# A change to a kernel

A Trainium2 kernel in raw Bass. Each change is traced through the code before it is run; then its result is given, and at the end why.

## The inputs

From the reference program:

~~~python
kernel_name = 'mk_xattn_ffn_d1_seqx_r4_f5fc03'
~~~

The reference program's inputs, by name, type and shape:

~~~text
x: float32 [8, 256, 512]
ctx_2048: float32 [8, 256, 512]
L0_xattn_Wi: float32 [1536, 16]
L0_xattn_bi: float32 [16]
L0_xattn_Wf: float32 [1536, 16]
L0_xattn_bf: float32 [16]
L0_xattn_ln_scale: float32 [512]
L0_ffn_gate_up_packed: int32 [2816, 64]
L0_ffn_gate_up_scales: float16 [4, 2816]
L0_ffn_down_packed: int32 [512, 176]
L0_ffn_down_scales: float16 [11, 512]
~~~

## The kernel

This version passes the check below. Parts that the changes do not touch are left out, as marked.

~~~python
from contextlib import ExitStack
import concourse.bass as bass
from concourse import mybir
F32 = mybir.dt.float32
F16 = mybir.dt.float16
I32 = mybir.dt.int32
ALU = mybir.AluOpType
ACT = mybir.ActivationFunctionType
AX = mybir.AxisListType
P = 128
B, S, E, NH = 8, 256, 512, 16
DH = E // NH
PAIRS = B // 2
TT = 2 * S // P
KT = E // P
HG = P // DH
I = 1408
FT = I // P
# ... lines 19 to 24 stand in the diff
EPS = 1e-6
FP4_SCALE = 16384.0
SIGN_MASK = 0x80008000 - (1 << 32)
MAGN_MASK = 0x0E000E00
VAR_MAX = 1e38
RSQRT_START = float(0x5F3759DF)
PARTS = ((0, 1), (2,), (3,))
GROWS = DH + NH
SPARE = 19
TURNS = (*range(KT, 2 * KT), *range(KT))
SCORES_AT = [1, 3, 5, 7, 9, 11, 13, 15]
EXPS = {h - 2: u for u, h in enumerate(SCORES_AT) if u}
# ... lines 37 to 42 stand in the diff
DN_PREP = {6: range(4), 7: range(4, 8), 8: range(8, FT)}
SPREAD = {SCORES_AT[1] + 3: 2, SCORES_AT[3] + 3: 3}
class Chain:
    def __init__(self, eng, sem):
        self.eng, self.sem, self.per, self.n, self.base = eng, sem, None, 0, 0
    def start(self, p):
        if self.per is None and self.n:
            self.per = self.n
        self.base = 0 if self.per is None else p * self.per
        self.n = 0
    def inc(self, ins):
        ins.then_inc(self.sem, 1)
        self.n += 1
    def wait(self):
        self.eng.wait_ge(self.sem, self.base + self.n)
    def link(self, ins):
        self.inc(ins)
        self.wait()
def xattn_ffn(nc, x, ctx, Wi, bi, Wf, bf, ln_scale, gu_packed, gu_scales, dn_packed, dn_scales, out):
# ... lines 62 to 64 left out
    negm_dram = nc.dram_tensor("negm_dram", (2 * NH, S), F32, kind="Internal").ap()
    es = ExitStack()
    with es:
        def sb(name, shape, dt=F32):
            return es.enter_context(nc.sbuf_tensor(name, shape, dt))
        def sem(name):
            return es.enter_context(nc.semaphore(name))
        ident = sb("ident", [P, P])
        ident16 = sb("ident16", [P, P], F16)
        neghalf = sb("neghalf", [P, TT])
        bias_col = sb("bias_col", [GROWS, 1])
        ln_row = sb("ln_row", [P, E])
        w_gate = sb("w_gate", [P, 3 * KT, GROWS])
        gu_val = sb("gu_val", [P, GU, KT, P], F16)
        w_down = sb("w_down", [P, FT, E])
        gu_scale = sb("gu_scale", [P, KT * GU])
        dn_scale = sb("dn_scale", [P, FT * KT])
        sc_raw = sb("sc_raw", [KT * GU, P], F16)
        dsc_raw = sb("dsc_raw", [FT * KT, P], F16)
        x_sb = sb("x_sb", [P, TT, E])
        x_res = sb("x_res", [P, TT, E])
        ctx_sb = sb("ctx_sb", [P, TT, E])
        tok = sb("tok", [P, TT, NH, DH + 1])
        xT = sb("xT", [P, 2 * KT, TT * P])
# ... lines 89 to 95 stand in the diff
        hT = sb("hT", [P, FT, TT * P])
        gates = negm[0:NH, 0].rearrange("q h s -> q (h s)").rearrange("q (g s) -> q g s", g=2)
        am = negm[0:NH, 1].rearrange("q h s -> q (h s)").rearrange("q (g s) -> q g s", g=2)
        lf = negm[0:NH, 2:4].rearrange("q u h s -> q (u h s)").rearrange("q (g s) -> q g s", g=4)
        nm = sb("nm", [NH, TT * P])
        aT = sb("aT", [P, 2, 2 * NH])
        floor = sb("floor", [P, 2, 2, NH])
        bst = sb("bst", [P, 2, TT, 6])
        mv = sb("mv", [P, 2, TT, 2])
        vv = sb("vv", [P, 2, TT])
        rs = sb("rs", [P, 2, TT])
        rk = sb("rk", [P, TT])
        vmean = sb("vmean", [P, 2, TT * NH])
        hn = sb("hn", [P, 4, TT * NH])
        hr = sb("hr", [P, TT * NH])
        ssq = sb("ssq", [P, TT])
        ms = sb("ms", [P, TT])
        yr = sb("yr", [P, TT])
# ... lines 114 to 128 left out
        yn = tok[:].rearrange("p a b c -> p a (b c)")[:, :, 0:E]
        osq = dmat[:].rearrange("p a b c d -> p (a b c d)")[:, 0:TT * E].rearrange(
            "p (g d) -> p g d", d=DH)
        pf = es.enter_context(nc.psum_tensor("pf", [P, 4, 512], F32))
        pq = es.enter_context(nc.psum_tensor("pq", [P, 3, 512], F32))
        po = es.enter_context(nc.psum_tensor("po", [P, 512], F32))
        pm = pq[:, 2]
# ... lines 136 to 139 left out
        def bank(q, h, g):
            if spare(q, h):
                return pq[:, g] if g < 3 else po[:]
# ... lines 143 to 145 left out
        def bank_y(p, n):
            if isinstance(p, int) and p == 0:
                return pq[:, n % 2]
            return pq[:, 2] if n % 2 == 0 else po[:]
# ... lines 150 to 158 left out
        const_ready = sem("const_ready")
# ... lines 160 to 178 left out
        v_ready = sem("v_ready")
# ... lines 180 to 183 left out
        gT_done = sem("gT_done")
        absf_ready = sem("absf_ready")
        softp_ready = sem("softp_ready")
        nm_ready = sem("nm_ready")
        am_ready = sem("am_ready")
        back_done = sem("back_done")
        aT_ready = sem("aT_ready")
# ... lines 191 to 196 stand in the diff
        pv_done = sem("pv_done")
        o_read = sem("o_read")
        osq_ready = sem("osq_ready")
        oscaled = sem("oscaled")
        hvar_ready = sem("hvar_ready")
        ols_ready = sem("ols_ready")
        x1_ready = sem("x1_ready")
# ... lines 204 to 210 left out
        t_ready = sem("t_ready")
        tsum_ready = sem("tsum_ready")
        acc_ready = sem("acc_ready")
# ... lines 214 to 218 left out
        ms_ready = sem("ms_ready")
        yr_ready = sem("yr_ready")
        o_ready = sem("o_ready")
        def take_wait(eng):
            eng.sem_inc(waits_taken, 1)
        block = es.enter_context(nc.Block())
        @block.sync
# ... lines 226 to 231 stand in the diff
                sp.dma_start(ctx_sb[:], ctx_pairs[p]).then_inc(s_ctx, 16)
            def load_xg(p, q):
                if q is not None:
                    sp.wait_ge(acc_ready, 4 * FT * q + 4 * FT)
                elif p > 0:
                    sp.wait_ge(dn32_ready, 4 * KT)
                sp.dma_start(xg, x_pairs[p]).then_inc(s_xg, 16)
            def load_x(p):
                sp.dma_start(x_sb[:], x_pairs[p]).then_inc(s_x, 16)
            def keep_residual(q):
                sp.wait_ge(yn_ready, q + 1)
                take_wait(sp)
                sp.wait_ge(x1_ready, 4 * q + 4)
                take_wait(sp)
                sp.dma_start(x_res[:], x_sb[:]).then_inc(s_res, 16)
                sp.wait_ge(s_res, 16 * q + 16)
                take_wait(sp)
            def spread_negm(p):
                sp.wait_ge(nm_ready, p + 1)
                take_wait(sp)
                sp.wait_ge(am_ready, 2 * p + 2)
                take_wait(sp)
                if not (isinstance(p, int) and p == 0):
                    sp.wait_ge(exp_done, UNITS * p)
                sp.dma_start(negm_dram.rearrange("(b h) s -> h b s", b=2),
                             nm[:].rearrange("h (b s) -> h b s", b=2)).then_inc(s_nm, 16)
                sp.wait_ge(s_nm, 16 * p + 16)
                take_wait(sp)
                load_units(range(1))
                sp.wait_ge(back_done, p + 1)
                take_wait(sp)
                load_units(range(1, 4))
            def late_negm(p):
                for u in range(4, UNITS):
                    sp.wait_ge(exp_done, UNITS * p + u - 3)
                    load_units((u,))
            def load_units(units):
                for u in units:
                    hg, b = u // 2, u % 2
                    r = b * NH + hg * HG
                    sp.dma_start(negm[:, u % 4].rearrange("q h s -> q (h s)"),
                                 negm_dram[r:r + HG, :].rearrange("h s -> (h s)").partition_broadcast(P)
                                 ).then_inc(s_negm[u % 4], 16)
            def store(q, tiles):
                for tt in tiles:
                    sp.wait_ge(o_ready, TT * (q + 1) + tt + 1)
                    sp.dma_start(out_pairs[q][:, tt], x_res[:, tt]).then_inc(s_out, 16)
                if tt == TT - 1:
                    sp.wait_ge(s_out, 16 * TT * q + 16 * TT)
                    take_wait(sp)
            def iteration(p, q, n):
                if q is not None:
# ... lines 284 to 293 stand in the diff
                if n is not None:
                    spread_negm(n)
                if q is not None:
                    store(q, range(2, TT))
            load_xg(0, None)
            load_ctx(0)
            for i, w in enumerate((Wi, Wf)):
                sp.dma_start(w_gate[:, :, i * DH:i * DH + NH], w.rearrange("(k q) h -> q k h", q=P)
                             ).then_inc(s_const, 16)
            for i, v in enumerate((bi, bf)):
                sp.dma_start(bias_col[i * DH:i * DH + NH], v.rearrange("(h o) -> h o", o=1)
# ... lines 305 to 318 left out
        def _(pool):
            def setup():
                pool.memset(ident[:], 0.0).then_inc(const_ready, 1)
                pool.wait_ge(const_ready, 1)
                pool.affine_select(out=ident[:], in_=ident[:], compare_op=ALU.not_equal, fill=1.0, base=0,
                                   pattern=[[-1, P]], channel_multiplier=1).then_inc(const_ready, 1)
                pool.wait_ge(const_ready, 2)
                pool.tensor_copy(ident16[:], ident[:]).then_inc(const_ready, 1)
                pool.memset(neghalf[:], -0.5).then_inc(const_ready, 1)
# ... lines 328 to 334 stand in the diff
            def centre_v(p):
                pool.wait_ge(vmean_ready, p + 1)
                pool.wait_ge(s_ctx, 16 * p + 16)
                if not (isinstance(p, int) and p == 0):
                    pool.wait_ge(pv_done, UNITS * p)
                for tt in range(TT):
                    m = vmean[:, 1, tt * NH:(tt + 1) * NH].unsqueeze(2).to_broadcast([P, NH, DH])
                    pool.tensor_tensor(v_sb[:, tt, :, 0:DH],
                                       ctx_sb[:, tt].rearrange("q (h d) -> q h d", d=DH), m, ALU.add
                                       ).then_inc(v_ready, 1)
# ... lines 345 to 355 stand in the diff
                for tt in range(TT):
                    pool.wait_ge(osq_ready, 2 * p + 1 + tt // 2)
                    o = tok[:, tt, :, 0:DH]
                    pool.tensor_tensor(o, o, ln_row[:].rearrange("q (h d) -> q h d", d=DH), ALU.mult
                                       ).then_inc(ols_ready, 1)
                pool.wait_ge(s_x, 16 * p + 16)
                for tt in range(TT):
                    pool.wait_ge(oscaled, TT * p + tt + 1)
                    xt = x_sb[:, tt].rearrange("q (h d) -> q h d", d=DH)
                    pool.tensor_tensor(xt, xt, tok[:, tt, :, 0:DH], ALU.add).then_inc(x1_ready, 1)
# ... lines 366 to 368 left out
            def sum_t(q, h):
                pool.wait_ge(t_ready, 4 * FT * q + 2 * h + 2)
                t = ffn[:, 2 * (h % 2)]
                pool.tensor_tensor(t, t, ffn[:, 2 * (h % 2) + 1], ALU.add).then_inc(tsum_ready, 1)
            def gated(q, j):
                pool.wait_ge(acc_ready, 4 * FT * q + 4 * j + 4)
                pool.wait_ge(gg_ready, FT * q + j + 1)
                pool.tensor_tensor(hT[:, j], ffn[:, 6 + j % 2], th[:, j % 2], ALU.mult
                                   ).then_inc(h_ready, 1)
            def down(q, part):
                pool.wait_ge(ms_ready, 3 * q + part + 1)
                c = slice(PARTS[part][0], PARTS[part][-1] + 1)
# ... lines 381 to 425 left out
        @block.scalar
        def _(act):
            chain = Chain(act, act_g)
            def read_xT(p, half):
                for m in range(half * KT, half * KT + KT):
                    n = TURNS[m]
# ... lines 432 to 438 stand in the diff
                act.wait_ge(absf_ready, p + 1)
                chain.link(act.activation(lf[:, 1], lf[:, 0], ACT.Exp, scale=-1.0))
                act.activation(lf[:, 2], lf[:, 1], ACT.Ln, bias=1.0).then_inc(softp_ready, 1)
            def floors(p):
                act.wait_ge(aT_ready, p + 1)
                if not (isinstance(p, int) and p == 0):
                    act.wait_ge(hvar_ready, p)
# ... lines 446 to 451 stand in the diff
                act.wait_ge(aT_ready, p + 1)
                if u >= 2:
                    act.wait_ge(pv_done, UNITS * p + u - 1)
                elif not (isinstance(p, int) and p == 0):
# ... lines 456 to 466 stand in the diff
                act.wait_ge(pv_done, UNITS * p + u + 1)
                act.activation(tok[:, 2 * b:2 * b + 2, hg * HG:(hg + 1) * HG, :].rearrange(
                                   "q c h d -> q c (h d)"),
# ... lines 470 to 476 stand in the diff
                               ).then_inc(osq_ready, 1)
            def read_yT(p):
                for n in range(KT):
                    act.wait_ge(yT_done, KT * p + n + 1)
                    if n == 0 and not (isinstance(p, int) and p == 0):
                        act.wait_ge(pu_done, 8 * FT * p)
                    act.activation(yT[:, 0, n], bank_y(p, n), ACT.Copy).then_inc(yh_ready, 1)
            def scale_t(q, h):
                o = h // 2 + h % 2 * FT
                if h >= 2:
                    act.wait_ge(acc_ready, 4 * FT * q + 2 * h - 3)
                for g in range(2):
                    act.wait_ge(pu_done, 8 * FT * q + 4 * h + g + 1)
                    act.activation(ffn[:, 2 * (h % 2) + g], bank(q, h, g), ACT.Copy,
                                   scale=gu_scale[:, g * GU + o:g * GU + o + 1]).then_inc(t_ready, 1)
            def tanh(q, j):
                act.wait_ge(acc_ready, 4 * FT * q + 4 * j + 2)
# ... lines 494 to 524 left out
            def iteration(p, q, n):
                for h in range(GU):
                    if q is not None:
                        scale_t(q, h)
                    elif h % 2 == 0 and h > 0:
# ... lines 530 to 573 left out
            iteration(None, PAIRS - 1, None)
        @block.tensor
        def _(pe):
            def turn_x(p, half):
                first = isinstance(p, int) and p <= 1
                for m in range(half * KT, half * KT + KT):
                    n = TURNS[m]
# ... lines 581 to 587 stand in the diff
                        pe.wait_ge(xn_ready, p + 1)
                    if m >= 2:
                        pe.wait_ge(xT_read, 2 * KT * p + m - 1)
                    for tt in range(TT):
                        c = slice((n % KT) * P, (n % KT + 1) * P)
                        src = xg[:, tt, c] if n < KT else ctx_sb[:, tt, c]
                        last = pe.transpose(pq[:, m % 2, tt * P:(tt + 1) * P], src, ident[:])
                    last.then_inc(xT_done, 1)
            def gate_sums(p):
# ... lines 597 to 599 left out
                elif not (isinstance(p, int) and p == 1):
                    pe.wait_ge(yh_ready, KT * p)
                    pe.wait_ge(yl_ready, KT * p)
                for k in range(2 * KT):
                    last = pe.matmul(pm[0:GROWS, :], w_gate[:, k], xT[:, k], start=(k == 0), stop=(k == 2 * KT - 1))
                last.then_inc(g_done, 1)
            def turn_back(p):
                pe.wait_ge(am_ready, 2 * p + 2)
                take_wait(pe)
                for w in range(2):
                    for c in range(2):
                        for b in range(2):
# ... lines 612 to 632 stand in the diff
                    pe.wait_ge(acc_ready, 4 * FT * q + 2)
                if u == 0:
                    pe.wait_ge(v_ready, TT * p + TT)
                if u > 0:
                    pe.wait_ge(o_read, UNITS * p + u)
# ... lines 638 to 657 stand in the diff
                    if n >= 2:
                        pe.wait_ge(yh_ready, KT * p + n - 1)
                        pe.wait_ge(yl_ready, KT * p + n - 1)
                    for tt in range(TT):
                        last = pe.transpose(bank_y(p, n)[:, tt * P:(tt + 1) * P],
                                            yn[:, tt, n * P:(n + 1) * P], ident[:])
                    last.then_inc(yT_done, 1)
            def ffn_up(q, h):
                if h == 0:
                    pe.wait_ge(yh_ready, KT * q + KT)
                    pe.wait_ge(yl_ready, KT * q + KT)
# ... lines 669 to 679 stand in the diff
                        pass
                    elif prev < 0 or spare(q, prev) != spare(q, h):
                        pe.wait_ge(o_ready, TT * q + g + 1)
                    elif g < 2:
                        pe.wait_ge(t_ready, 4 * FT * q + 2 * prev + 1 + g)
                    else:
                        pe.wait_ge(acc_ready, 4 * FT * q + 2 * prev - 1 + g)
                    for part in range(2):
                        last = pe.matmul(bank(q, h, g), gu_val[:, h // 2 + h % 2 * FT, g], yT[:, part, g],
                                         start=(part == 0), stop=(part == 1))
                    last.then_inc(pu_done, 1)
            def down(q, tt, js):
                if tt == 0 and js[0] == 0:
                    pe.wait_ge(t_ready, 4 * FT * (q + 1) - 2)
                if tt == 2 and js[0] == 0:
                    pe.wait_ge(acc_ready, 4 * FT * (q + 1) - 2)
                for j in js:
                    if tt == 0:
                        pe.wait_ge(h_ready, FT * q + j + 1)
                    last = pe.matmul(pf[:, tt], hT[:, j, tt * P:(tt + 1) * P], w_down[:, j],
                                     start=(j == 0), stop=(j == FT - 1))
                if js[-1] == FT - 1:
                    last.then_inc(dn_done, 1)
            def prepare(j):
                if j == 0:
                    pe.wait_ge(const_ready, 6)
# ... lines 706 to 709 left out
                for n in GU_PREP.get(j, ()):
# ... lines 711 to 715 left out
                    for o in range(2):
                        for g in range(KT):
                            k = (o * KT + g) * P
                            last = pe.transpose(
# ... lines 720 to 722 left out
                    last.then_inc(gut_done, 1)
                for n in DN_PREP.get(j, ()):
# ... lines 725 to 729 left out
                    for o in range(KT):
                        last = pe.transpose(
                            pf[:, n % 4, o * P:(o + 1) * P],
                            dn_f32[:, o, n * P:(n + 1) * P],
                            ident[:])
                    last.then_inc(dnt_done, 1)
            def iteration(p, q, n):
                for h in range(GU):
                    if q is not None:
                        ffn_up(q, h)
                    elif h % 2 == 0 and h > 0:
                        prepare(h // 2)
                    if p is not None:
                        if q is None and h in VALUES and VALUES[h] + 1 < UNITS:
                            scores(p, q, VALUES[h] + 1)
                        if h in VALUES:
                            values(p, q, VALUES[h])
                        if h in SCORES and (q is not None or SCORES[h] == 0):
                            scores(p, q, SCORES[h])
                if q is not None:
                    down(q, 0, range(FT))
                    down(q, 1, range(FT))
                    down(q, 2, range(5))
                if n is not None:
                    turn_x(n, 0)
                if p is not None and q is not None:
                    turn_y(p)
                if n is not None:
# ... lines 758 to 770 left out
            pe.wait_ge(const_ready, 6)
# ... lines 772 to 783 left out
        def _(dve):
            g1, g2, po_steps = Chain(dve, dve_g1), Chain(dve, dve_g2), Chain(dve, dve_p)
            def stats(chain, src, k, tt):
                chain.link(dve.bn_stats(bst[:, k, tt], src))
                take_wait(dve)
                chain.inc(dve.bn_aggr(mv[:, k, tt], bst[:, k, tt]))
            def norm1_sums(p):
# ... lines 791 to 794 left out
                g1.wait()
                dve.tensor_scalar(vv[:, 0], mv[:, 0, :, 1], EPS_LN, None, ALU.add).then_inc(var1_ready, 1)
            def norm1(p):
                dve.wait_ge(rstd1_ready, p + 1)
                for tt in range(TT):
                    last = dve.tensor_scalar(xg[:, tt], xg[:, tt], mv[:, 0, tt, 0:1], rs[:, 0, tt:tt + 1],
                                             ALU.subtract, ALU.mult)
                last.then_inc(xn_ready, 1)
            def v_means(p):
                dve.wait_ge(s_ctx, 16 * p + 16)
                g1.link(dve.tensor_reduce(vmean[:, 0], ctx_sb[:].rearrange("q t (h d) -> q (t h) d", d=DH),
                                       AX.X, ALU.add))
                dve.tensor_scalar(vmean[:, 1], vmean[:, 0], -1.0 / DH, None, ALU.mult).then_inc(vmean_ready, 1)
# ... lines 808 to 816 stand in the diff
            def gate_rows(p):
                g2.start(p)
                dve.wait_ge(g_done, p + 1)
                if isinstance(p, int) and p == 0:
                    dve.wait_ge(s_const, 16 * 7)
                f = slice(DH, DH + NH)
                g2.link(dve.tensor_scalar(gates[:, 1], pm[f, :], bias_col[f], None, ALU.add))
                dve.scalar_tensor_tensor(lf[:, 0], gates[:, 1], -1.0, gates[:, 1], ALU.mult, ALU.max
                                         ).then_inc(absf_ready, 1)
                g2.link(dve.tensor_scalar(gates[:, 0], pm[0:NH, :], bias_col[0:NH], None, ALU.add))
            def scans(p):
                dve.wait_ge(softp_ready, p + 1)
                g2.link(dve.scalar_tensor_tensor(lf[:, 3], gates[:, 1], 0.0, lf[:, 2], ALU.min, ALU.subtract))
                batches = slice(0, S), slice(S, 2 * S)
                for b in batches:
                    g2.inc(dve.tensor_tensor_scan(lf[:, 1, b], lf[:, 3, b], lf[:, 3, b], 0.0, ALU.add, ALU.min))
                g2.wait()
                ins = dve.tensor_tensor(am[:, 0], gates[:, 0], lf[:, 1], ALU.subtract)
                ins.then_inc(am_ready, 1)
                dve.wait_ge(am_ready, 2 * p + 1)
                for b in batches:
                    g2.inc(dve.tensor_tensor_scan(lf[:, 2, b], am[:, 0, b], am[:, 0, b], -3.0e38,
                                                  ALU.max, ALU.max))
                g2.wait()
# ... lines 841 to 846 stand in the diff
                dve.wait_ge(back_done, p + 1)
                dve.tensor_copy(aT[:].rearrange("q c n -> q (c n)"), pm[:, 0:4 * NH]).then_inc(aT_ready, 1)
            def products(p, u, blks):
# ... lines 850 to 864 stand in the diff
                                       ALU.max))
                link(dve.tensor_scalar(hn[:, 1], hn[:, 1], EPS, None, ALU.add))
                link(dve.tensor_tensor(hn[:, 2], hn[:, 1], hn[:, 1], ALU.mult))
                dve.wait_ge(osq_ready, 2 * p + 2)
                link(dve.tensor_reduce(hn[:, 0], osq, AX.X, ALU.add))
                link(dve.tensor_scalar(hn[:, 1], hn[:, 0], 1.0 / DH, None, ALU.mult))
                dve.scalar_tensor_tensor(hn[:, 3], hn[:, 2], EPS, hn[:, 1], ALU.mult, ALU.add
# ... lines 872 to 876 left out
                link(dve.tensor_scalar(hr[:].bitcast(I32), hn[:, 0].bitcast(I32), -1.0, RSQRT_START,
                                       ALU.mult, ALU.add))
                for _ in range(3):
                    link(dve.tensor_tensor(hn[:, 0], hr[:], hr[:], ALU.mult))
                    link(dve.scalar_tensor_tensor(hn[:, 1], hn[:, 0], -0.5, hn[:, 3], ALU.mult, ALU.mult))
                    link(dve.scalar_tensor_tensor(hr[:], hn[:, 1], 1.5, hr[:], ALU.add, ALU.mult))
                for tt in range(TT):
                    dve.wait_ge(ols_ready, TT * p + tt + 1)
                    o = tok[:, tt, :, 0:DH]
                    r = hr[:, tt * NH:(tt + 1) * NH].unsqueeze(2).to_broadcast([P, NH, DH])
                    dve.tensor_tensor(o, o, r, ALU.mult).then_inc(oscaled, 1)
            def norm2_sums(p):
# ... lines 889 to 891 left out
                po_steps.wait()
                dve.tensor_scalar(vv[:, 1], mv[:, 1, :, 1], EPS_LN, None, ALU.add).then_inc(var2_ready, 1)
            def norm2(p):
                dve.wait_ge(rstd2_ready, p + 1)
                po_steps.link(dve.tensor_scalar(rk[:], rs[:, 1], PX, None, ALU.mult))
                for tt in range(TT):
                    last = dve.tensor_scalar(yn[:, tt].rearrange("q (w i h) -> q w h i", i=4, h=2),
                                             x_sb[:, tt].rearrange("q (w h i) -> q w h i", i=4, h=2),
                                             mv[:, 1, tt, 0:1], rk[:, tt:tt + 1], ALU.subtract, ALU.mult)
                last.then_inc(yn_ready, 1)
            def low_yT(p):
                for n in range(KT):
                    dve.wait_ge(yh_ready, KT * p + n + 1)
                    dve.tensor_tensor(yT[:, 1, n], bank_y(p, n), yT[:, 0, n], ALU.subtract
                                      ).then_inc(yl_ready, 1)
            def ffn_up(q, h, p, u):
                j, w = h // 2, h % 2
                o = j + w * FT
                if u is not None:
                    products(p, u, (0,))
                acc = ffn[:, 4 + 2 * w + j % 2]
                if w == 1 and j >= 2:
                    dve.wait_ge(h_ready, FT * q + j - 1)
                dve.wait_ge(tsum_ready, 2 * FT * q + h + 1)
# ... lines 916 to 929 stand in the diff
                                         ALU.add, ALU.mult).then_inc(gg_ready, 1)
            def down(q, part):
                tiles = PARTS[part]
                c = slice(tiles[0], tiles[-1] + 1)
                dve.wait_ge(ss_ready, TT * q + tiles[-1] + 1)
                dve.tensor_scalar(ms[:, c], ssq[:, c], 1.0 / E, EPS, ALU.mult, ALU.add).then_inc(ms_ready, 1)
                dve.wait_ge(yr_ready, 3 * q + part + 1)
                dve.wait_ge(s_res, 16 * q + 16)
                for tt in tiles:
                    dve.scalar_tensor_tensor(x_res[:, tt], pf[:, tt], yr[:, tt:tt + 1], x_res[:, tt],
                                             ALU.mult, ALU.add).then_inc(o_ready, 1)
# ... lines 941 to 945 left out
            def decode(words, dst, a, bb, i):
# ... lines 947 to 950 left out
                                           ALU.bitwise_and))
                else:
                    step(dve.tensor_scalar(bb, words, 3, MAGN_MASK, ALU.logical_shift_right,
                                           ALU.bitwise_and))
                step(dve.tensor_tensor(dst(i), a, bb, ALU.bitwise_or))
                if i == 3:
# ... lines 957 to 963 stand in the diff
                dve.wait_ge(s_words, 32)
                o = slice(j * FT, (j + 1) * FT)
                a, bb = (bits[:, k * FT * NW:(k + 1) * FT * NW].rearrange("q (o w) -> q o w", o=FT)
                         for k in range(2))
                for i in range(4):
                    decode(gu_words[:, o], lambda i: gu_bits[:, o, :, i], a, bb, i)
            def prepare_down(j):
# ... lines 971 to 980 left out
                for i in range(4):
                    s = dn_scale[:].rearrange("q (g o) -> q g o", o=KT)[:, :, o]
                    dve.tensor_tensor(
                        dn_f32[:, o].rearrange("q (g w h i) -> q i g w h", g=FT, h=2, i=4)[:, i],
                        dn_fp4[:, o, i], s.unsqueeze(2).unsqueeze(3).to_broadcast([P, FT, 16, 2]),
                        ALU.mult).then_inc(dn32_ready, 1)
            def iteration(p, q, n):
# ... lines 988 to 1007 stand in the diff
                    gate_rows(n)
                    norm2(p)
                    scans(n)
                    low_yT(p)
# ... lines 1012 to 1017 stand in the diff
                if p is not None:
                    post(p)
                if n is not None:
                    norm1_sums(n)
                if p is not None:
                    norm2_sums(p)
# ... lines 1024 to 1028 left out
                if n is not None:
                    v_means(n)
# ... lines 1031 to 1045 left out
            v_means(0)
# ... lines 1047 to 1062 left out
def kernel(**inputs):
# ... lines 1064 to 1073 left out
    args.append(nc.dram_tensor("out_0", (B, S, E), F32, kind="ExternalOutput").ap())
# ... lines 1075 to 1077 left out
~~~

## The check

Each version is built for the chip and then run in the instruction-level simulator with its race detector on. The run must end, and the outputs must be finite and agree with the reference within bounds. A version can fail by a data race, a semaphore race, a deadlock, NaN or inf, wrong values, a read of memory that it has not written, or a refusal by the build. The simulator fills memory that was never written with NaN and refuses most reads of bytes that still belong to an earlier tile.

## Change 1, to the kernel above

~~~diff
--- before.py
+++ after.py
@@ -19,6 +19,7 @@
 GU = 2 * FT
 NW = E // 8
 DW = I // 8
+BLKS = 2
 UNITS = 2 * KT
 PX = 1024.0
 EPS_LN = 1e-5
@@ -37,6 +38,7 @@
 SCORES = {h: u for u, h in enumerate(SCORES_AT)}
 VALUES = {h + 1: u for u, h in enumerate(SCORES_AT)}
 READ_O = {h + 2: u for u, h in enumerate(SCORES_AT)}
+ADD = VALUES
 SQUARES = {16: 0, 18: 1}
 ALONE = 17
 GU_PREP = {0: range(5), 1: range(5, 7), 2: range(7, 9), 3: range(9, FT)}
@@ -89,7 +91,12 @@
         v_sb = sb("v_sb", [P, TT, NH, DH + 1])
         q_diag = sb("q_diag", [P, 2, HG, TT * P])
         negm = sb("negm", [P, 4, HG, S])
-        dmat = sb("dmat", [P, 2, 3, HG, P])
+        dmat = sb("dmat", [P, 2, BLKS, HG, P])
+        vw = sb("vw", [P, 2, HG, DH + 1])
+        state = sb("state", [P, 2, HG, DH + 1])
+        own_rows = sb("own_rows", [P, HG, DH + 1])
+        later = sb("later", [P, 2, HG, DH + 1])
+        decay = sb("decay", [P, 2, NH])
         yT = sb("yT", [P, 2, KT, TT * P], F16)
         ffn = sb("ffn", [P, 8, TT * P])
         th = sb("th", [P, 2, TT * P])
@@ -191,6 +198,11 @@
         floor_ready = sem("floor_ready")
         qdiag_ready = sem("qdiag_ready")
         qk_done = sem("qk_done")
+        vw_ready = sem("vw_ready")
+        st_done = sem("st_done")
+        state_ready = sem("state_ready")
+        later_ready = sem("later_ready")
+        o_whole = sem("o_whole")
         exp_done = sem("exp_done")
         mask_done = sem("mask_done")
         prod_done = sem("prod_done")
@@ -226,6 +238,8 @@
         def _(sp):
             def load_ctx(p):
                 if not (isinstance(p, int) and p == 0):
+                    sp.wait_ge(st_done, UNITS * p)
+                    take_wait(sp)
                     sp.wait_ge(xT_done, 2 * KT * p)
                     take_wait(sp)
                     sp.wait_ge(v_ready, TT * p)
@@ -284,10 +298,12 @@
                     keep_residual(q)
                 if p is not None:
                     load_x(p)
+                    late_negm(p)
+                    if q is None:
+                        load_xg(n, q)
                     if n is not None:
                         load_ctx(n)
-                    late_negm(p)
-                if n is not None:
+                if n is not None and q is not None:
                     load_xg(n, q)
                 if q is not None:
                     store(q, range(2))
@@ -328,7 +344,16 @@
                 pool.memset(v_sb[:, :, :, DH:DH + 1], 1.0).then_inc(const_ready, 1)
                 pool.memset(q_diag[:], 0.0).then_inc(const_ready, 1)
                 pool.memset(w_gate[:, :, NH:DH], 0.0).then_inc(const_ready, 1)
-                pool.wait_ge(const_ready, 7)
+                pool.memset(own_rows[:], float(DH) ** -0.5).then_inc(const_ready, 1)
+                pool.wait_ge(const_ready, 8)
+                pool.affine_select(out=own_rows[:], in_=own_rows[:], compare_op=ALU.is_ge, fill=0.0, base=0,
+                                   pattern=[[-DH, HG], [0, DH + 1]], channel_multiplier=1
+                                   ).then_inc(const_ready, 1)
+                pool.wait_ge(const_ready, 9)
+                pool.affine_select(out=own_rows[:], in_=own_rows[:], compare_op=ALU.is_ge, fill=0.0,
+                                   base=DH - 1, pattern=[[DH, HG], [0, DH + 1]], channel_multiplier=-1
+                                   ).then_inc(const_ready, 1)
+                pool.wait_ge(const_ready, 10)
             def rstd1(p):
                 pool.wait_ge(var1_ready, p + 1)
                 pool.tensor_tensor(rs[:, 0], vv[:, 0], neghalf[:, 0:TT], ALU.pow).then_inc(rstd1_ready, 1)
@@ -345,11 +370,18 @@
             def mask(p, u):
                 pool.wait_ge(exp_done, UNITS * p + u + 1)
                 take_wait(pool)
-                for blk in (0, 2):
+                for blk in range(BLKS):
                     d = dmat[:, u % 2, blk]
                     pool.affine_select(out=d, in_=d, compare_op=ALU.is_ge, fill=0.0, base=0,
                                        pattern=[[0, HG], [1, P]], channel_multiplier=-1
                                        ).then_inc(mask_done, 1)
+                hg, b = u // 2, u % 2
+                if u == 0:
+                    pool.wait_ge(v_ready, TT * p + TT)
+                pool.wait_ge(mask_done, 2 * UNITS * p + 2 * u + 1)
+                pool.tensor_tensor(vw[:, u % 2], v_sb[:, 2 * b, hg * HG:(hg + 1) * HG, :],
+                                   dmat[:, u % 2, 0, :, P - 1:P].to_broadcast([P, HG, DH + 1]), ALU.mult
+                                   ).then_inc(vw_ready, 1)
             def post(p):
                 if isinstance(p, int) and p == 0:
                     pool.wait_ge(s_const, 16 * 7)
@@ -432,7 +464,8 @@
                     act.wait_ge(xT_done, 2 * KT * p + m + 1)
                     if m == 0 and not (isinstance(p, int) and p == 0):
                         act.wait_ge(qdiag_ready, NH * p)
-                        act.wait_ge(qk_done, 3 * UNITS * p)
+                        act.wait_ge(qk_done, BLKS * UNITS * p)
+                        act.wait_ge(pv_done, UNITS * p)
                     act.activation(xT[:, n], pq[:, m % 2], ACT.Copy).then_inc(xT_read, 1)
             def softplus(p):
                 chain.start(p)
@@ -446,6 +479,8 @@
                 act.activation(floor[:].rearrange("q b c h -> q c b h"),
                                pm[:, 4 * NH:8 * NH].rearrange("q (c b h) -> q c b h", c=2, b=2),
                                ACT.Exp).then_inc(floor_ready, 1)
+                act.activation(decay[:].rearrange("q b h -> q (b h)"), pm[:, 8 * NH:10 * NH], ACT.Exp
+                               ).then_inc(floor_ready, 1)
             def exps(p, u):
                 hg, b = u // 2, u % 2
                 act.wait_ge(s_negm[u % 4], 32 * p + 16 * (u // 4) + 16)
@@ -456,11 +491,9 @@
                     act.wait_ge(hvar_ready, p)
                 for h in range(HG):
                     bh = b * NH + hg * HG + h
-                    act.activation(dmat[:, u % 2, 0:2, h],
-                                   negm[:, u % 4, h].rearrange("q (c s) -> q c s", c=2), ACT.Exp,
-                                   bias=aT[:, 0, bh:bh + 1])
-                    last = act.activation(dmat[:, u % 2, 2, h], negm[:, u % 4, h, P:S], ACT.Exp,
-                                          bias=aT[:, 1, bh:bh + 1])
+                    for c in range(BLKS):
+                        last = act.activation(dmat[:, u % 2, c, h], negm[:, u % 4, h, c * P:(c + 1) * P],
+                                              ACT.Exp, bias=aT[:, c, bh:bh + 1])
                 last.then_inc(exp_done, 1)
             def read_o(p, u):
                 hg, b = u // 2, u % 2
@@ -470,7 +503,7 @@
                                po[:, 0:2 * HG * (DH + 1)].rearrange("q (c n) -> q c n", c=2),
                                ACT.Copy).then_inc(o_read, 1)
             def squares(p, b):
-                act.wait_ge(o_read, UNITS * p + UNITS - 1 + b)
+                act.wait_ge(o_whole, UNITS * p + UNITS - 1 + b)
                 act.wait_ge(pv_done, UNITS * p + UNITS - 1 + b)
                 g = slice(b * 2 * NH, (b + 1) * 2 * NH)
                 act.activation(osq[:, g], tok[:].rearrange("q t h d -> q (t h) d")[:, g, 0:DH], ACT.Square
@@ -581,7 +614,8 @@
                     if m == 0:
                         pe.wait_ge(s_ctx, 16 * p + 16)
                         if not (isinstance(p, int) and p == 0):
-                            pe.wait_ge(prod_done, 3 * UNITS * p)
+                            pe.wait_ge(prod_done, BLKS * UNITS * p)
+                            pe.wait_ge(later_ready, UNITS * p)
                         if not first:
                             pe.wait_ge(t_ready, 4 * FT * (p - 1))
                     if m == KT:
@@ -612,21 +646,31 @@
                             k = (2 * (2 * w + c) + b) * NH
                             last = pe.transpose(pm[:, k:k + NH], am[:, w, b * S + c * P:b * S + (c + 1) * P],
                                                 ident[0:NH, 0:NH])
+                for b in range(2):
+                    last = pe.transpose(pm[:, (8 + b) * NH:(9 + b) * NH], lf[:, 0, b * S + P:(b + 1) * S],
+                                        ident[0:NH, 0:NH])
                 last.then_inc(back_done, 1)
             def scores(p, q, u):
                 hg, b = u // 2, u % 2
                 pe.wait_ge(qdiag_ready, NH * p + HG * (hg + 1))
                 if u == 0:
-                    pe.wait_ge(floor_ready, p + 1)
-                for blk, (t, s) in enumerate(((0, 0), (0, 1), (1, 1))):
+                    pe.wait_ge(floor_ready, 2 * p + 2)
+                for blk in range(BLKS):
                     if u > 0:
-                        pe.wait_ge(prod_done, 3 * UNITS * p + 3 * u - 2 + blk)
+                        pe.wait_ge(prod_done, BLKS * UNITS * p + BLKS * (u - 1) + blk + 1)
                     elif q is not None:
-                        pe.wait_ge(*((t_ready, 4 * FT * q + 1), (t_ready, 4 * FT * q + 2),
-                                     (acc_ready, 4 * FT * q + 1))[blk])
-                    k0, q0 = b * S + t * P, b * S + s * P
-                    pe.matmul(pq[:, blk], xT[:, KT + hg, k0:k0 + P],
-                              q_diag[:, hg % 2, :, q0:q0 + P], start=True, stop=True).then_inc(qk_done, 1)
+                        pe.wait_ge(*((t_ready, 4 * FT * q + 1), (acc_ready, 4 * FT * q + 1))[blk])
+                    t0 = b * S + blk * P
+                    pe.matmul(pq[:, 2 * blk], xT[:, KT + hg, t0:t0 + P],
+                              q_diag[:, hg % 2, :, t0:t0 + P], start=True, stop=True).then_inc(qk_done, 1)
+                pe.wait_ge(vw_ready, UNITS * p + u + 1)
+                if u > 0:
+                    pe.wait_ge(later_ready, UNITS * p + u)
+                elif q is not None:
+                    pe.wait_ge(t_ready, 4 * FT * q + 2)
+                pe.matmul(pq[:, 1, 0:HG * (DH + 1)], ctx_sb[:, 2 * b, hg * P:(hg + 1) * P],
+                          vw[:, u % 2].rearrange("q h d -> q (h d)"), start=True, stop=True
+                          ).then_inc(st_done, 1)
             def values(p, q, u):
                 hg, b = u // 2, u % 2
                 if u == 0 and q is not None:
@@ -638,20 +682,21 @@
                 elif not (isinstance(p, int) and p == 0):
                     pe.wait_ge(o_read, UNITS * p)
                 for s in range(2):
-                    pe.wait_ge(prod_done, 3 * UNITS * p + 3 * u + 1 + 2 * s)
+                    pe.wait_ge(prod_done, BLKS * UNITS * p + BLKS * u + 1 + s)
                     for h in range(HG):
-                        o = po[:, (s * HG + h) * (DH + 1):(s * HG + h + 1) * (DH + 1)]
-                        head = hg * HG + h
-                        for t in range(s + 1):
-                            last = pe.matmul(o, dmat[:, u % 2, s + t, h], v_sb[:, 2 * b + t, head],
-                                             start=(t == 0), stop=(t == s))
-                last.then_inc(pv_done, 1)
+                        pe.matmul(po[:, (s * HG + h) * (DH + 1):(s * HG + h + 1) * (DH + 1)],
+                                  dmat[:, u % 2, s, h], v_sb[:, 2 * b + s, hg * HG + h],
+                                  start=True, stop=True)
+                pe.wait_ge(state_ready, UNITS * p + u + 1)
+                pe.matmul(pq[:, 1, HG * (DH + 1):2 * HG * (DH + 1)], xT[:, hg, b * S + P:(b + 1) * S],
+                          state[:, u % 2].rearrange("q h d -> q (h d)"), start=True, stop=True
+                          ).then_inc(pv_done, 1)
             def turn_y(p):
                 pe.wait_ge(yn_ready, p + 1)
                 if isinstance(p, int) and p == 0:
                     pe.wait_ge(xT_read, 2 * KT * 2)
                 else:
-                    pe.wait_ge(prod_done, 3 * UNITS * (p + 1))
+                    pe.wait_ge(prod_done, BLKS * UNITS * (p + 1))
                     pe.wait_ge(o_read, UNITS * (p + 1))
                     pe.wait_ge(acc_ready, 4 * FT * p)
                 for n in range(KT):
@@ -669,11 +714,12 @@
                 prev = h - 1 if h and spare(q, h - 1) == spare(q, h) else h - 2
                 if spare(q, h) and h == 0:
                     pe.wait_ge(xT_read, 2 * KT * (q + 2))
-                    pe.wait_ge(floor_ready, q + 2)
+                    pe.wait_ge(floor_ready, 2 * (q + 2))
                     pe.wait_ge(o_read, UNITS * (q + 1))
                 elif spare(q, h) and (prev < 0 or not spare(q, prev)):
                     pairs = PAIRS if isinstance(q, int) and q == PAIRS - 1 else q + 2
-                    pe.wait_ge(prod_done, 3 * UNITS * pairs)
+                    pe.wait_ge(prod_done, BLKS * UNITS * pairs)
+                    pe.wait_ge(later_ready, UNITS * pairs)
                     pe.wait_ge(o_read, UNITS * pairs)
                 for g in range(KT):
                     if spare(q, h) and (prev < 0 or not spare(q, prev)):
@@ -808,9 +854,9 @@
             def spread_q(p, hg):
                 dve.wait_ge(xT_read, 2 * KT * p + KT + hg + 1)
                 if isinstance(p, int) and p == 0 and hg == 0:
-                    dve.wait_ge(const_ready, 7)
+                    dve.wait_ge(const_ready, 10)
                 if hg >= 2:
-                    dve.wait_ge(qk_done, 3 * UNITS * p + 6 * (hg - 1))
+                    dve.wait_ge(qk_done, BLKS * (UNITS * p + 2 * (hg - 1)))
                 for h in range(HG):
                     r = slice(h * DH, (h + 1) * DH)
                     dve.tensor_copy(q_diag[r, hg % 2, h], xT[r, hg]).then_inc(qdiag_ready, 1)
@@ -841,6 +887,12 @@
                 if not (isinstance(p, int) and p == 0):
                     dve.wait_ge(s_nm, 16 * p)
                 dve.tensor_scalar(nm[:], lf[:, 2], -1.0, None, ALU.mult).then_inc(nm_ready, 1)
+                dve.wait_ge(nm_ready, p + 1)
+                for b in range(2):
+                    c = slice(b * S + P, (b + 1) * S)
+                    g2.inc(dve.tensor_scalar(lf[:, 0, c], nm[:, c], nm[:, b * S + P - 1:b * S + P], None,
+                                             ALU.subtract))
+                g2.wait()
                 dve.scalar_tensor_tensor(am[:, 1], lf[:, 2], -1.0, lf[:, 1], ALU.mult, ALU.subtract
                                          ).then_inc(am_ready, 1)
             def read_a(p):
@@ -850,15 +902,34 @@
                 for blk in blks:
                     if blk == 0:
                         dve.wait_ge(mask_done, 2 * UNITS * p + 2 * u + 2)
-                    dve.wait_ge(qk_done, 3 * UNITS * p + 3 * u + blk + 1)
+                    dve.wait_ge(qk_done, BLKS * UNITS * p + BLKS * u + blk + 1)
                     d = dmat[:, u % 2, blk].rearrange("q h s -> q (h s)")
-                    dve.scalar_tensor_tensor(d, pq[:, blk], float(DH) ** -0.5, d, ALU.mult, ALU.mult
+                    dve.scalar_tensor_tensor(d, pq[:, 2 * blk], float(DH) ** -0.5, d, ALU.mult, ALU.mult
                                              ).then_inc(prod_done, 1)
+            def keep_state(p, u):
+                dve.wait_ge(st_done, UNITS * p + u + 1)
+                dve.tensor_tensor(state[:, u % 2], pq[:, 1, 0:HG * (DH + 1)].rearrange(
+                    "q (h d) -> q h d", h=HG), own_rows[:], ALU.mult).then_inc(state_ready, 1)
+            def later_part(p, u):
+                hg, b = u // 2, u % 2
+                dve.wait_ge(pv_done, UNITS * p + u + 1)
+                if u == 0:
+                    dve.wait_ge(floor_ready, 2 * p + 2)
+                dve.tensor_tensor(later[:, u % 2], pq[:, 1, HG * (DH + 1):2 * HG * (DH + 1)].rearrange(
+                                      "q (h d) -> q h d", h=HG),
+                                  decay[:, b, hg * HG:(hg + 1) * HG].unsqueeze(2).to_broadcast(
+                                      [P, HG, DH + 1]), ALU.mult).then_inc(later_ready, 1)
+            def add_later(p, u):
+                hg, b = u // 2, u % 2
+                dve.wait_ge(o_read, UNITS * p + u + 1)
+                dve.wait_ge(later_ready, UNITS * p + u + 1)
+                o = tok[:, 2 * b + 1, hg * HG:(hg + 1) * HG, :]
+                dve.tensor_tensor(o, o, later[:, u % 2], ALU.add).then_inc(o_whole, 1)
             def post(p):
                 link = po_steps.link
                 po_steps.start(p)
                 sums = tok[:].rearrange("q t h d -> q (t h) d")
-                dve.wait_ge(o_read, UNITS * p + UNITS)
+                dve.wait_ge(o_whole, UNITS * p + UNITS)
                 link(dve.scalar_tensor_tensor(hn[:, 0], sums[:, :, DH], -1.0, sums[:, :, DH],
                                               ALU.mult, ALU.max))
                 link(dve.tensor_tensor(hn[:, 1], hn[:, 0], floor[:].rearrange("q b c h -> q (b c h)"),
@@ -916,14 +987,13 @@
                 dve.wait_ge(pu_done, 8 * FT * q + 4 * h + 3)
                 dve.scalar_tensor_tensor(acc, bank(q, h, 2), gu_scale[:, 2 * GU + o:2 * GU + o + 1],
                                          ffn[:, 2 * w], ALU.mult, ALU.add).then_inc(acc_ready, 1)
-                if u is not None:
-                    products(p, u, (1,))
                 dve.wait_ge(pu_done, 8 * FT * q + 4 * h + 4)
                 dve.wait_ge(acc_ready, 4 * FT * q + 2 * h + 1)
                 dve.scalar_tensor_tensor(acc, bank(q, h, 3), gu_scale[:, 3 * GU + o:3 * GU + o + 1],
                                          acc, ALU.mult, ALU.add).then_inc(acc_ready, 1)
                 if u is not None:
-                    products(p, u, (2,))
+                    products(p, u, (1,))
+                    keep_state(p, u)
             def gate(q, j):
                 dve.wait_ge(th_ready, FT * q + j + 1)
                 dve.scalar_tensor_tensor(th[:, j % 2], th[:, j % 2], 1.0, ffn[:, 4 + j % 2],
@@ -957,7 +1027,7 @@
                     dve.sem_inc(fp4_ready, 1)
             def gate_weights():
                 dve.wait_ge(s_const, 16 * 7)
-                dve.wait_ge(const_ready, 7)
+                dve.wait_ge(const_ready, 10)
                 dve.tensor_tensor(w_gate[:, KT:2 * KT], w_gate[:, KT:2 * KT], w_gate[:, 2 * KT:3 * KT],
                                   ALU.add).then_inc(wg_ready, 1)
             def prepare_up(j):
@@ -988,20 +1058,24 @@
                 for h in range(GU):
                     u = SCORES.get(h) if p is not None else None
                     if u is not None and q is None:
-                        products(p, u, range(3))
+                        products(p, u, range(BLKS))
+                        keep_state(p, u)
                     if q is not None:
                         if h % 2 == 0 and h > 0:
                             gate(q, h // 2 - 1)
                         ffn_up(q, h, p, u)
                     elif 3 <= h < 11:
                         prepare_down(h - 3)
+                    if p is not None and h in VALUES:
+                        later_part(p, VALUES[h])
+                    if p is not None and h in ADD:
+                        add_later(p, ADD[h])
                     if p is not None and h in SPREAD:
                         spread_q(p, SPREAD[h])
                     if q is None and h == 12:
                         norm1_sums(n)
                     if q is None and h == 14:
                         norm1(n)
-                        v_means(n)
                 if q is None:
                     post(p)
                     norm2_sums(p)
@@ -1012,6 +1086,7 @@
                     read_a(n)
                     spread_q(n, 0)
                     spread_q(n, 1)
+                    v_means(n)
                     return
                 if q is not None:
                     gate(q, FT - 1)
~~~

### Trace

1. Hunks in order.
 - Constants: `BLKS = 2`, `ADD = VALUES`.
 - SBUF: `dmat` goes from 3 blocks to 2; `vw`, `state`, `own_rows`, `later`, `decay` are new.
 - Semaphores: `vw_ready`, `st_done`, `state_ready`, `later_ready`, `o_whole` are new.
 - sync: `load_ctx` waits on `st_done`; `late_negm` and `load_xg` move.
 - pool setup: `own_rows` memset and two selects, `const_ready` up to 10.
 - pool `mask`: two blocks, then `vw`.
 - scalar: `read_xT` counts, `decay` in `floors`, `exps` per block, `squares` on `o_whole`.
 - tensor: `turn_x` waits; `turn_back` adds two transposes of `lf[:, 0]`; `scores` uses banks `pq` 0 and 2 plus a state matmul into `pq` 1; `values` has single matmuls plus a state product into `pq` 1; `turn_y` and `ffn_up` counts.
 - vector: `spread_q` counts, `scans` writes `lf[:, 0]`, `products` uses `pq[:, 2 * blk]`, new `keep_state`, `later_part`, `add_later`; `post` waits on `o_whole`; `v_means` moves; the iteration calls the new helpers.

2. Space. `dmat` loses 2*4*128*4 = 4096 bytes per partition. Added are `vw` 1056, `state` 1056, `later` 1056, `own_rows` 528 and `decay` 128, in all 3824. The total shrinks. `osq` views `dmat` as TT*E = 2048 elements, and 2*2*4*128 = 2048, so the view still fits.

3. Constants. The increments are ident 1, select 2, ident16 3, neghalf 4, v_sb 5, q_diag 6, w_gate 7, own_rows 8, selects 9 and 10. Each select waits on the one before. The first keeps partition - 32h >= 0, the second 31 + 32h - partition >= 0, so each head keeps its own rows. The vector engine's waits become 10, which matches.

4. Does the rewrite of `lf[:, 0]` clash with earlier readers? `softplus` reads `lf[:, 0]` in its first activation, and `scans` starts with `dve.wait_ge(softp_ready, p + 1)`, which follows it. `turn_back` waits on `am_ready, 2 * p + 2`, incremented after `g2.wait()` has covered both subtractions. The load of negm slot 2, which overlays `lf[:, 0]`, waits on `back_done`, now on the added transposes. Ordered.

5. `decay` reads `pm` columns 128 to 159, written by the added transposes. `floors` waits on `aT_ready`, so the vector read of the same bank is complete. `floor_ready` now gains 2 per pair; `scores` at u = 0 waits for `2 * p + 2` before writing `pq[:, 2]`, the same bank as `pm`. Closed.

6. The pool's `vw` reads `dmat[:, u % 2, 0]` column 127 after `mask_done, 2 * UNITS * p + 2 * u + 1`. The count is met by the first block's select of this unit. The `products` call waits for +2 only, so may it overwrite block 0 while `vw` reads it? In `scores` the score matmuls are issued before `pe.wait_ge(vw_ready, ...)`, and `products` waits on `qk_done` and `mask_done` only. For u = 0, `mask_done` = 2 and `qk_done` = 1 release the vector write to `dmat[:, 0, 0]`, while the pool's `tensor_tensor` may still read column 127 of each head. No printed line orders that write after `vw_ready`. This is a possible write-after-read race, carried to the last step.

7. Next, the order on the tensor queue when q is None. The unchanged iteration reads `if q is None and h in VALUES and VALUES[h] + 1 < UNITS: scores(p, q, VALUES[h] + 1)`, and only then `if h in VALUES: values(p, q, VALUES[h])`. Scores therefore run one unit ahead of values in the first pair's iteration.
 - h = 1: `SCORES[1]` = 0, so scores(0, None, 0). With u = 0 and q None there is no `prod_done` or `later_ready` wait. It waits for `vw_ready` 1, then the state matmul raises `st_done` to 1.
 - h = 2: `VALUES[2]` = 0, so scores(0, None, 1) comes first, then values(0, None, 0).

8. Inside scores(0, None, 1): `prod_done` waits for 1 and 2. They are met by products(0, 0, range(2)) on the vector engine at h = 1, which needs only `qk_done` and `mask_done`. `vw_ready` >= 2 needs exps(0, 1) and mask(0, 1); exps(0, 1) uses the other dmat slot and its printed lines need no `pv_done` for u = 1 on p = 0. Then comes `pe.wait_ge(later_ready, UNITS * p + u)`, which is `later_ready` >= 1.

9. Who raises `later_ready`? Only `later_part`. later_part(0, 0) begins with `dve.wait_ge(pv_done, UNITS * p + u + 1)`, that is `pv_done` >= 1. The one increment of `pv_done` is on the last matmul of `values`, and values(0, None, 0) stands behind scores(0, None, 1) in the same tensor stream. The stream stops at its wait, and the vector stream stops at `pv_done` >= 1. Neither value can change: a closed cycle.

10. Could another order save it? The tensor iteration is outside every hunk, so the look-ahead remains. The first pair has no q before it: `ffn_up(q, h)` needs that pair's yT, and both the tensor and the vector iteration carry a branch for q None with p set (`prepare`, `products(p, u, range(BLKS))`). The calls themselves are left out, but no other branch could process pair 0.

11. The steady iteration, for contrast: with q set, values(u-1) is at h = 2u and scores(u) at h = 2u+1, so `later_ready` = 8p + u comes from later_part(u-1) at h = 2u on the vector engine. `add_later` there waits on `o_read` from scalar at h = 2u+1, whose `scale_t` needs ffn_up(q, 2u+1), issued before scores(u). Where no unit is looked ahead there is no cycle.

12. Forecast. The hang in pair 0 at h = 2 is certain on every schedule: `later_ready` >= 1 needs `pv_done` >= 1, which needs a matmul queued behind that wait. The race of step 6 would be met at h = 1, slightly earlier, but depends on whether the detector sees column 127 unordered. A stopped run is the stronger expectation, with the data race second.

Verdict before the run: it deadlocks (chance of passing: 2 in 100).

### Result

The version failed with a data race.

~~~text
RaceCondition: Single-core race (core 0)
WRITE(dmat) without proper synchronization with prior op READ(dmat) which is Pool instruction #23, but this WRITE is only synchronized with Pool instructions through #22.
Prior Instruction I-317 :  PL TensorTensor wait:S[mask_done]>=1 out=[dt.float32@vw_set:[[264, 128], [1, 132]]] in=[dt.float32@v_sb_set:[[2112, 128], [1, 132]], dt.float32@dmat_set+127:[[2048, 128], [128, 4], [0, 33]]] op=AluOpType.mult  update:S[vw_ready]++1
Current Instruction I-4379 : DVE TensorScalarPtr wait:S[qk_done]>=1 out=[dt.float32@dmat_set:[[2048, 128], [1, 512]]] in=[dt.float32@pq_set:[[1536, 128], [1, 512]], 0.1767766952966369, dt.float32@dmat_set:[[2048, 128], [1, 512]]] op0=AluOpType.mult reverse0=False op1=AluOpType.mult reverse1=False apply_transpose=False is_tensor_scalar_addr=False is_scalar_tensor_tensor=True is_tensor_tensor_scan=False negate_second_output=False  update:S[prod_done]++1
~~~

## Trying a fix

Step 6 found this race: pool `vw` (I-317) reads `dmat` column 127 while `products` (I-4379), released by `qk_done` >= 1, overwrites block 0. `products` must wait on `vw_ready`. The deadlock of steps 7 to 9 also stands, so the tensor look-ahead must go.

~~~diff
--- before.py
+++ after.py
@@ -787,9 +787,7 @@
                         prepare(h // 2)
                     if p is not None:
-                        if q is None and h in VALUES and VALUES[h] + 1 < UNITS:
-                            scores(p, q, VALUES[h] + 1)
                         if h in VALUES:
                             values(p, q, VALUES[h])
-                        if h in SCORES and (q is not None or SCORES[h] == 0):
+                        if h in SCORES:
                             scores(p, q, SCORES[h])
                 if q is not None:
@@ -903,4 +901,5 @@
                     if blk == 0:
                         dve.wait_ge(mask_done, 2 * UNITS * p + 2 * u + 2)
+                        dve.wait_ge(vw_ready, UNITS * p + u + 1)
                     dve.wait_ge(qk_done, BLKS * UNITS * p + BLKS * u + blk + 1)
                     d = dmat[:, u % 2, blk].rearrange("q h s -> q (h s)")
~~~

The count `UNITS * p + u + 1` names this unit's pool read, which follows the masks already awaited, so it closes the race without a new cycle. In pair 0, values(u) now precedes scores(u + 1), so `later_part` can raise `later_ready` and bank `pq[:, 1]` stays ordered. No space or semaphore total changes. The left-out waits of the pool, `gate_sums` and scalar iterations remain the main risk, along with a second race so far hidden. Chance of passing: 77 in 100.

The patched version passed the check.

The run confirms that with both edits the race is gone and the kernel ends. Neither edit was run alone, and the version was not run on a chip. The vector wait cures the race. The other edit orders more than needed. "so the tensor look-ahead must go" is false: moving only the `vw_ready` and `later_ready` waits and the state matmul behind `values` would break the cycle on the printed lines. The edit gives up pair 0's early score matmuls.

## Why change 1 failed

The rule, borne out by the message and the code: a semaphore raised by earlier instructions of an engine does not cover a later one. Before the change the selects were the last Pool accesses of `dmat`, and `mask_done` covered them. The Trainium skill's big-picture page calls unsynchronised access to the same memory a real hazard. On a chip the Pool cores could read column 127 already multiplied by scores and give a wrong state (not run).

The trace in hindsight. Step 6 found the exact pair, but called it "a possible write-after-read race", and step 12 ranked it below the hang because it "depends on whether the detector sees column 127 unordered". That ranking is the error. The check looks for a missing order, not for a collision in time, and the race at h = 1 is met before the hang at h = 2.

The hang of steps 7 to 10 stands on the printed lines, but no run reached it: the race stopped the first, and the patched version removes the look-ahead as well. The byte counts in step 2 and the semaphore counts in steps 3 and 11 recount correctly.

To carry over. When a change adds a reader on another engine to a buffer that is later rewritten in place, check that the rewrite is ordered after the new read itself. Between two faults, an uncovered pair met earlier in the program outranks a later hang.
